# Conditioned transformer layer: rotary causal attention, LoRA and top-two mixture of experts

A Trainium2 kernel in raw Bass, and a series of changes to it. Each change is traced through the code, then its result is given.

The kernel runs five engine streams under one block, and semaphores alone order them. SP loads weights and per-batch data, and the Scalar engine makes the float32r high part of most operands. The Vector or Pool engine subtracts to get the low part, and the Tensor engine multiplies high by high, high by low and low by high. Ten `fuse(n)` calls, which build the fused weights in `fused_w` and `lora_g`, are interleaved with the first two batches and pass through the PSUM banks `x_ps` and `c_ps` to `split_fused(n)` on the Scalar and then the Vector engine. The `ROUNDS` loop then overlaps conditioning, scores, context and expert work of neighbouring batches in eight shared PSUM banks.

## The inputs

The reference program's inputs, by name, type and shape:

~~~text
x: float32 [8, 128, 512]
itok_B_3_7: int32 [8]
itok_B_0_2: int32 [8]
L0_cond_weight: float32 [8, 512, 512]
L0_attn_Wq: float32 [512, 512]
L0_attn_Wk: float32 [512, 128]
L0_attn_Wv: float32 [512, 128]
L0_attn_Wo: float32 [512, 512]
L0_attn_cos: float32 [512, 16]
L0_attn_sin: float32 [512, 16]
L0_cond2_W: float32 [512, 512]
L0_cond2_lora_A: float32 [5, 512, 32]
L0_cond2_lora_B_w: float32 [512, 32]
L0_ffn_W_base: float32 [512, 512]
L0_ffn_b_base: float32 [512]
L0_ffn_W_router: float32 [8, 512]
L0_ffn_A: float32 [8, 16, 512]
L0_ffn_B: float32 [8, 512, 16]
~~~

## The kernel

This version passes the check below. Parts that the changes do not touch are left out, as marked.

~~~python
from contextlib import ExitStack
import concourse.bass as bass
from concourse import mybir
ALU = mybir.AluOpType
ACT = mybir.ActivationFunctionType
AX_X = mybir.AxisListType.X
AX_XY = mybir.AxisListType.XY
F32 = mybir.dt.float32
F32R = mybir.dt.float32r
U32 = mybir.dt.uint32
I32 = mybir.dt.int32
BF16 = mybir.dt.bfloat16
P = 128
MASKED = -3.0e38
def build_program(nc, x, x_t, cond_ids, lora_ids, cond_w_t, w_q, w_kv, w_o, cos, sin, w2, lora_a, lora_b,
                  base_t, base_bias, router_t, experts_a_t, experts_b, out):
    BATCH, T, D = x.shape
    assert T == P
    KT = D // P
    HD = cos.shape[1]
    KV = w_kv.shape[1] // 2
    GROUPS = KV // HD
    PER = D // KV
    HEADS = GROUPS * PER
    PAIRS = GROUPS // 2
    TILE = 2 * HD
    assert KV == P and TILE == 32 and PAIRS == 4 and PER == 4
    EXPERTS = router_t.shape[1]
    RANK = experts_a_t.shape[1] // EXPERTS
    LR = lora_a.shape[2]
    GATES = EXPERTS + EXPERTS * RANK
    NCOND, NLORA = cond_w_t.shape[0], lora_a.shape[0]
    QK = D + KV
    QKV = D + 2 * KV
    FFN = GATES + D
    HALF = FFN // 2
    LEFT = D - HALF
    SCORE_SCALE = float(HD) ** -0.5
    LORA_SCALE = 16 / 32
    MOE_SCALE = 32 / 16
    with ExitStack() as ctx:
        def sb(name, shape, dt=F32):
            return ctx.enter_context(nc.sbuf_tensor(name, shape, dt))
        def sem(name):
            return ctx.enter_context(nc.semaphore(name))
        assert P // LR == 4
        LOW_X, LOW_B, LOW_A = 1, 2, 3
        class Pair:
            def __init__(self, hi, lo):
                self.hi, self.lo = hi, lo
        def pair(name, shape):
            return Pair(sb(name + "_hi", shape, F32R), sb(name + "_lo", shape, F32R))
        bank = [ctx.enter_context(nc.psum_tensor(f"bank{i}", [P, 512], F32)) for i in range(8)]
        s_ps = bank[0:4]
        c_ps, d_ps, x_ps, y_ps = bank[4:8]
        SIDE = slice(D - P, D)
# ... lines 57 to 65 left out
        def part(at, size):
            return shared[:, at:at + KT * size].rearrange("p (k n) -> p k n", k=KT)
# ... lines 68 to 168 left out
                                                      sem("out_ready"))
        FUSED = 2 * (KT + 1)
        ctx_ps = lambda r, e: ((c_ps, s_ps[0]) if r == LAST else (y_ps, c_ps) if r == LAST - 1 else (c_ps, d_ps))[e]
        attn_ps = lambda r: s_ps[1] if r == LAST else y_ps if r == LAST - 1 else x_ps
        max_ps = lambda t: d_ps if t == LAST else c_ps
        left_ps = lambda r: s_ps[2] if r == LAST else c_ps
        base_ps = lambda r: s_ps[0] if r == LAST else c_ps
        right_ps = lambda r: s_ps[3] if r == LAST else x_ps
        fused_cols = (slice(0, HALF), slice(HALF, FFN))
        fused_ps = lambda n: (c_ps if n % 2 and n < 8 else x_ps)[:, 0:HALF]
        four_times = lambda t: t[:, :, :].unsqueeze(2).broadcast_to([P, KT, P // LR, LR])
        f32 = lambda ap: ap.bitcast(F32)
        flat = lambda t: t[:, :, :].rearrange("p a b -> p (a b)")
        ROUNDS = range(1, BATCH - 1)
        LAST = BATCH - 1
        batch = lambda b: 0 <= b < BATCH
        tile_rows = lambda j: slice(j * TILE, (j + 1) * TILE)
        block = ctx.enter_context(nc.Block())
        @block.sync
        def _(sp):
            def load_condition(g):
                n = sp.value_load(ids[0:1, g:g + 1], min_val=0, max_val=NCOND - 1)
                if g == 1:
                    sp.wait_ge(cond_lo_first, KT)
                else:
                    sp.wait_ge(cond_lo, KT * (g - 1))
                sp.wait_ge(xt_lo, g)
# ... lines 196 to 209 left out
            def store(q):
                sp.wait_ge(out_ready, q + 1)
                sp.dma_start(out[q:q + 1, :, :].rearrange("a s d -> s (a d)"), out_sb[:, :]).then_inc(out_free, 16)
            stage_qkv = stage_a[:, :].rearrange("p (k n) -> p k n", k=KT)
            stage_ffn = stage_d[:, :].rearrange("p (k n) -> p k n", k=KT)
            def first_loads():
                sp.dma_start(ids[0:1, 0:BATCH], cond_ids.rearrange("(a n) -> a n", a=1)).then_inc(ids_in, 16)
                sp.dma_start(ids[0:1, BATCH:2 * BATCH], lora_ids.rearrange("(a n) -> a n", a=1)).then_inc(ids_in, 16)
                sp.dma_start(xt_raw[:, :, :], x_t[0:1, :, :].rearrange("a (k p) s -> p (a k) s", p=P)
                             ).then_inc(xt_in, 16)
                sp.dma_start(lora_b_raw[:, :, :], lora_b.rearrange("(k p) r -> p k r", p=P)).then_inc(lb_in, 16)
                for src, at in ((router_t, 0), (experts_a_t, EXPERTS)):
                    sp.dma_start(stage_ffn[:, :, at:at + src.shape[1]], src.rearrange("(k p) n -> p k n", p=P)
                                 ).then_inc(ffn_in, 16)
                sp.wait_ge(ids_in, 32)
                n = sp.value_load(ids[0:1, 0:1], min_val=0, max_val=NCOND - 1)
                for k in range(KT):
                    sp.dma_start(cond_raw[:, k:k + 1, :], cond_w_t[bass.ds(n, 1), k * P:(k + 1) * P, :]
                                 .rearrange("a p o -> p a o")).then_inc(cond_first_in[k], 16)
                for k in range(KT):
                    sp.dma_start(stage_ffn[:, k, GATES:FFN], base_t[k * P:(k + 1) * P, :]).then_inc(base_in[k], 16)
                for k in range(KT):
                    sp.dma_start(stage_b[:, k * D:(k + 1) * D], w2[k * P:(k + 1) * P, :]).then_inc(w2_in[k], 16)
                for k in range(KT):
# ... lines 234 to 237 left out
            def later_weights():
                sp.dma_start(bias_row[:, :], base_bias.partition_broadcast(P)).then_inc(bias_in, 16)
                sp.dma_start(stage_c[:, :], experts_b).then_inc(b_in, 16)
                sp.wait_ge(w2_lo, KT)
                sp.dma_start(stage_b[:, :].rearrange("p (k n) -> p k n", k=KT),
                             w_o.rearrange("(k p) n -> p k n", p=P)).then_inc(o_in, 16)
# ... lines 244 to 262 left out
        def _(pool):
            def tables():
                pool.memset(ident[:, :], 0.0).then_inc(zeroed, 1)
                pool.memset(causal[:, :], 0.0).then_inc(zeroed, 1)
                pool.memset(later[:, :, :], 0.0).then_inc(zeroed, 1)
                pool.wait_ge(zeroed, 3)
                pool.affine_select(out=ident[:, :], in_=ident[:, :], compare_op=ALU.not_equal, fill=1.0, base=0,
                                   pattern=[[-1, P]], channel_multiplier=1).then_inc(tables_made, 1)
                pool.affine_select(out=causal[:, :], in_=causal[:, :], compare_op=ALU.is_ge, fill=MASKED,
                                   base=0, pattern=[[-1, P]], channel_multiplier=1).then_inc(tables_made, 1)
                for j in range(PAIRS):
                    pool.wait_ge(tables_made, 2 + j)
                    pool.affine_select(out=later[tile_rows(j), :, :], in_=later[tile_rows(j), :, :],
                                       compare_op=ALU.is_ge, fill=MASKED, base=0, pattern=[[-TILE, PAIRS], [1, P]],
                                       channel_multiplier=-1).then_inc(tables_made, 1)
                pool.wait_ge(tables_made, 2 + PAIRS)
                for i in range(2):
                    for e in range(2):
                        pool.memset(v_ones[i][e][:, :, 1, :], 1.0).then_inc(zeroed, 1)
                pool.memset(max_cols[:, :, 2:4, :], 0.0).then_inc(zeroed, 1)
                pool.iota(expert_no[:, :], [[1, EXPERTS]], base=0, channel_multiplier=0,
                          allow_small_or_imprecise_dtypes=True).then_inc(zeroed, 1)
                pool.memset(out_sb[:, :], 0.0).then_inc(out_free, 16)
            def split_xt(g):
                pool.wait_ge(xt_hi, g + 1)
                pool.tensor_tensor(xt.lo[:, :, :], xt_raw[:, :, :], f32(xt.hi[:, :, :]), ALU.subtract
                                   ).then_inc(xt_lo, 1)
            def split_condition(g, k):
                pool.wait_ge(cond_hi, KT * g + k + 1)
                pool.tensor_tensor(cond_w.lo[:, k, :], cond_raw[:, k, :], f32(cond_w.hi[:, k, :]), ALU.subtract
                                   ).then_inc(cond_lo, 1)
            def split_output():
                for k in range(KT):
                    pool.wait_ge(o_hi, k + 1)
                    pool.tensor_tensor(o_w.lo[:, k, :], stage_b[:, k * D:(k + 1) * D], f32(o_w.hi[:, k, :]),
                                       ALU.subtract).then_inc(o_lo, 1)
            def split_experts():
                pool.wait_ge(b_hi, 1)
                pool.tensor_tensor(moe_b.lo, stage_c[:, :], f32(moe_b.hi), ALU.subtract).then_inc(b_lo, 1)
            def split_a(b):
                pool.wait_ge(a_hi, b + 1)
                pool.tensor_tensor(lora_aw[:, :, LOW_A, :], a_raw[:, :, :], f32(lora_aw[:, :, 0, :]), ALU.subtract
                                   ).then_inc(a_lo, 1)
            def add_rotated(f, multiplied, at, w):
                pool.wait_ge(multiplied, f + 1)
                pool.tensor_tensor(qk[:, at:at + w], rope_a[:, at:at + w], rope_b[:, at:at + w], ALU.add
                                   ).then_inc(qk_ready, 1)
            def add_bias(r):
                if r == 0:
                    pool.wait_ge(bias_in, 16)
                pool.wait_ge(x1_ready, r + 1)
                if r > 0:
                    pool.wait_ge(out_ready, r)
                pool.tensor_tensor(x1_bias[:, :], x1[:, :], bias_row[:, :], ALU.add).then_inc(x1b_ready, 1)
            tables()
            split_xt(0)
# ... lines 319 to 322 left out
                add_rotated(f, rope_q, 0, D)
                split_condition(f + 1, 2)
                split_condition(f + 1, 3)
                split_xt(f + 1)
            for t in ROUNDS:
                f, r, g = t + 1, t - 1, t + 2
                prep = batch(f) and batch(g)
                if t == 1:
                    split_output()
                    split_experts()
                if prep:
                    split_condition(g, 0)
                    split_condition(g, 1)
                if batch(r):
                    split_a(r)
                if prep:
                    split_condition(g, 2)
                if batch(f):
                    add_rotated(f, rope_k, D, KV)
# ... lines 342 to 351 left out
        def _(act):
            def copy(out, in_, scale=1.0):
                return nc.scalar.activation(out, in_, ACT.Copy, scale=scale)
            def split_xt(g):
                act.wait_ge(xt_in, 16 * (g + 1))
                copy(flat(xt.hi), flat(xt_raw)).then_inc(xt_hi, 1)
            def split_condition(g, ks):
                for k in ks:
                    if g == 0:
                        act.wait_ge(cond_first_in[k], 16)
                    else:
                        act.wait_ge(cond_in, 16 * g)
                    copy(cond_w.hi[:, k, :], cond_raw[:, k, :]).then_inc(cond_hi, 1)
            def split_qkv(k):
                act.wait_ge(qkv_in[k], 32)
                copy(qkv_w.hi[:, k, :], stage_a[:, k * QKV:(k + 1) * QKV]).then_inc(qkv_hi, 1)
            def split_rank():
                act.wait_ge(lb_in, 16)
                copy(lora_bw.hi[:, :, :, :], four_times(lora_b_raw)).then_inc(lb_hi, 1)
            def split_second(k):
                act.wait_ge(w2_in[k], 16)
                copy(w2_w.hi[:, k, :], stage_b[:, k * D:(k + 1) * D]).then_inc(w2_hi, 1)
            def split_ffn(k):
                act.wait_ge(ffn_in, 32)
                act.wait_ge(base_in[k], 16)
                copy(ffn_w.hi[:, k, :], stage_d[:, k * FFN:(k + 1) * FFN]).then_inc(ffn_hi, 1)
            def split_fused(n):
                act.wait_ge(fused, n + 1)
                to = lora_g[:, fused_cols[n % 2]] if n < 2 else fused_w.hi[:, n // 2 - 1, fused_cols[n % 2]]
                copy(to, fused_ps(n)).then_inc(fused_hi, 1)
            def split_output():
                act.wait_ge(o_in, 16)
                act.wait_ge(fused, FUSED)
                for k in range(KT):
                    copy(o_w.hi[:, k, :], stage_b[:, k * D:(k + 1) * D]).then_inc(o_hi, 1)
                act.wait_ge(b_in, 16)
                copy(moe_b.hi, stage_c[:, :]).then_inc(b_hi, 1)
            def split_a(b):
                act.wait_ge(a_in, 16 * (b + 1))
                copy(lora_aw[:, :, 0:LOW_A, :], a_raw[:, :, :].unsqueeze(2).broadcast_to([P, KT, LOW_A, LR])
                     ).then_inc(a_hi, 1)
            def exp_top(q):
                act.wait_ge(gating, 6 * q + 4)
                nc.scalar.activation(top_exp[:, :], top_less[:, :], ACT.Exp).then_inc(top_exped, 1)
            def copy_c(f):
                act.wait_ge(c_done, f + 1)
                copy(turn[:, :], y_ps[:, :]).then_inc(c_copied, 1)
            def split_hidden(q):
                act.wait_ge(ht_done, q + 1)
                copy(hidden_t.hi, d_ps[:, SIDE]).then_inc(ht_hi, 1)
            def split_c(f):
                act.wait_ge(ct_done, f + 1)
                copy(flat(c_t.hi), y_ps[:, :]).then_inc(ct_hi, 1)
            def spread_maxima(t):
                if t > 0:
                    act.wait_ge(scored_t, 8 * t)
                act.wait_ge(max_t, t + 1)
                for p in range(PER):
                    last = copy(max_rows[:, p, :], max_ps(t)[:, SIDE], own_p[:, p:p + 1])
                last.then_inc(max_spread, 1)
            def split_context(r):
                act.wait_ge(ctx_normed, r + 1)
                copy(flat(ctx_t.hi), ctx_n[:, :]).then_inc(ctx_hi, 1)
            def copy_v(f):
                act.wait_ge(kv_done, f + 1)
                if f == 0:
                    act.wait_ge(zeroed, 9)
                v = d_ps[:, KV:2 * KV].rearrange("s (j e d) -> s j e d", e=2, d=HD)
                for e in range(2):
                    copy(v_ones[f % 2][e][:, :, 0, :], v[:, :, e, :]).then_inc(v_ready, 1)
            def split_qk(f):
                act.wait_ge(qkt_done, f + 1)
                if f == 0:
                    act.wait_ge(owns_made, 3)
                for e in range(2):
                    copy(k_pad[f % 2].hi[:, e, :], d_ps[:, SIDE], own_e[:, e:e + 1]).then_inc(k_hi, 1)
                copy(flat(q_t[f % 2].hi), y_ps[:, :], SCORE_SCALE).then_inc(q_hi, 1)
            def exp_scores(t, e):
                if t == 0:
                    act.wait_ge((qkv_lo, ffn_lo)[e], KT)
                if t > 0:
                    act.wait_ge(ctx_done, 2 * t - 1 + e)
                for j in range(PAIRS):
                    act.wait_ge(scored_t, 8 * t + PAIRS * e + j + 1)
                    nc.scalar.activation(probs_t[e][j], s_ps[j][:, :], ACT.Exp).then_inc(exped, 1)
            def split_x1(r):
                act.wait_ge(x1t_done, r + 1)
                copy(flat(x1_t.hi), attn_ps(r)[:, :]).then_inc(x1t_hi, 1)
            def split_low(r):
                act.wait_ge(low_done, r + 1)
                copy(low_t, d_ps[:, 0:P], LORA_SCALE).then_inc(low_hi, 1)
            split_xt(0)
            split_rank()
# ... lines 445 to 455 left out
            split_qkv(1)
            split_fused(1)
            split_qkv(2)
            split_qkv(3)
            split_fused(2)
            split_fused(3)
            split_condition(1, range(2))
            copy_v(0)
            split_condition(1, range(2, KT))
            split_fused(4)
            split_xt(1)
            split_fused(5)
            split_qk(0)
            split_fused(6)
            copy_c(1)
            split_fused(7)
            split_c(1)
            split_condition(2, range(KT))
            split_xt(2)
            copy_v(1)
            spread_maxima(0)
            exp_scores(0, 0)
            split_qk(1)
            split_fused(8)
            exp_scores(0, 1)
            split_fused(9)
            split_a(0)
            split_output()
            for t in ROUNDS:
                f, r, q, g = t + 1, t - 1, t - 2, t + 2
                prep = batch(f) and batch(g)
                if batch(q):
                    exp_top(q)
                if batch(f):
                    copy_c(f)
# ... lines 491 to 532 left out
        def _(dve):
            def low_of(lo, value, hi):
                return nc.vector.tensor_tensor(lo, value, f32(hi), ALU.subtract)
            def owns():
                dve.wait_ge(tables_made, 1)
                nc.vector.tensor_reduce(own_e[:, :], ident[:, :].rearrange("r (j e d) -> r e j d", e=2, d=HD), AX_XY,
                                        ALU.add).then_inc(owns_made, 1)
# ... lines 540 to 545 left out
                for e in range(2):
                    nc.vector.tensor_copy(pick_max[e][:, :], own_max[:, e:e + 1].broadcast_to([P, P])
                                          ).then_inc(owns_made, 1)
                dve.wait_ge(tables_made, 2 + PAIRS)
                nc.vector.tensor_copy(ident_b[:, :], ident[:, :]).then_inc(owns_made, 1)
                nc.vector.tensor_copy(later_b[:, :, :], later[:, :, :]).then_inc(owns_made, 1)
            def split_condition(k):
                dve.wait_ge(cond_hi, k + 1)
                low_of(cond_w.lo[:, k, :], cond_raw[:, k, :], cond_w.hi[:, k, :]).then_inc(cond_lo_first, 1)
            def split_qkv(k):
                dve.wait_ge(qkv_hi, k + 1)
                low_of(qkv_w.lo[:, k, :], stage_a[:, k * QKV:(k + 1) * QKV], qkv_w.hi[:, k, :]).then_inc(qkv_lo, 1)
            def sign_sin():
                dve.wait_ge(tables_in, 32)
                nc.vector.tensor_scalar(rope_sin[:, 0:HD // 2], rope_sin[:, 0:HD // 2], -1.0, None, ALU.mult
                                        ).then_inc(sin_signed, 1)
            def split_rank():
                dve.wait_ge(lb_hi, 1)
                low_of(lora_bw.lo[:, :, :, :], four_times(lora_b_raw), lora_bw.hi[:, :, :, :]).then_inc(lb_lo, 1)
            def split_second(k):
                dve.wait_ge(w2_hi, k + 1)
                low_of(w2_w.lo[:, k, :], stage_b[:, k * D:(k + 1) * D], w2_w.hi[:, k, :]).then_inc(w2_lo, 1)
            def split_ffn(k):
                dve.wait_ge(ffn_hi, k + 1)
                low_of(ffn_w.lo[:, k, :], stage_d[:, k * FFN:(k + 1) * FFN], ffn_w.hi[:, k, :]).then_inc(ffn_lo, 1)
            def split_fused(n):
                dve.wait_ge(fused_hi, n + 1)
                cols = fused_cols[n % 2]
                if n < 2:
                    rows = slice(LOW_B * LR, (LOW_B + 1) * LR)
                    low_of(lora_g[rows, cols], fused_ps(n)[rows, :], lora_g[rows, cols]).then_inc(fused_lo, 1)
                else:
                    low_of(fused_w.lo[:, n // 2 - 1, cols], fused_ps(n), fused_w.hi[:, n // 2 - 1, cols]
                           ).then_inc(fused_lo, 1)
            def maxima(t, p):
                dve.wait_ge(scored, PER * t + (2 if p < 2 else PER))
                if t > 0 or p > 1:
                    dve.wait_ge(maxed, HEADS * t + 2 * PAIRS * (p - 1))
                nc.vector.memset(waited[0:1, p:p + 1], 0.0)
                for j in range(PAIRS):
                    for e in range(2):
                        at = (p % 2) * 2 * P + e * P
                        nc.vector.tensor_tensor_reduce(thrown[:, p % 2, j, e, :], s_ps[j][:, at:at + P], causal[:, :], -1.0,
                                                       -MASKED, ALU.add, ALU.min,
                                                       neg_max[:, j, 2 * p + e:2 * p + e + 1]).then_inc(maxed, 1)
            def split_maxima(t):
                if t > 0:
                    dve.wait_ge(max_t, t)
                dve.wait_ge(maxed, HEADS * (t + 1))
                nc.vector.tensor_copy(max_cols[:, :, 0, :].bitcast(F32R), neg_max[:, :, :]).then_inc(max_split, 1)
                dve.wait_ge(max_split, 2 * t + 1)
                nc.vector.tensor_tensor(max_cols[:, :, 1, :], neg_max[:, :, :], max_cols[:, :, 0, :], ALU.subtract
                                        ).then_inc(max_split, 1)
            def turn_context(r, e):
                dve.wait_ge(ctx_done, 2 * r + e + 1)
                if r > 0:
                    dve.wait_ge(ctx_scaled, 2 * r - 1 + e)
                nc.vector.transpose(turned[e][:, :, :, :].rearrange("q b s d -> q (b s d)"), ctx_ps(r, e)[:, :]
                                    ).then_inc(ctx_turned, 1)
# ... lines 605 to 613 left out
            def turn_back(r):
                dve.wait_ge(ctx_scaled, 2 * (r + 1))
                if r > 0:
                    dve.wait_ge(ctx_lo, r)
                nc.vector.transpose(ctx_n[:, :], scaled[:, :, :, :].rearrange("q b e d -> q (b e d)")
                                    ).then_inc(ctx_normed, 1)
            def split_context(r):
                dve.wait_ge(ctx_hi, r + 1)
                low_of(flat(ctx_t.lo), ctx_n[:, :], flat(ctx_t.hi)).then_inc(ctx_lo, 1)
            def split_c(f):
                dve.wait_ge(ct_hi, f + 1)
                low_of(flat(c_t.lo), y_ps[:, :], flat(c_t.hi)).then_inc(ct_lo, 1)
            def rotate(f, src, at, n):
                half = HD // 2
# ... lines 628 to 635 left out
            def rotate_q(f):
                dve.wait_ge(q_done, f + 1)
                if f == 0:
                    dve.wait_ge(sin_signed, 1)
                else:
                    dve.wait_ge(qkt_done, f)
                rotate(f, y_ps, 0, D // HD).then_inc(rope_q, 1)
            def rotate_k(f):
                dve.wait_ge(v_ready, 2 * (f + 1))
                if f == 0:
                    dve.wait_ge(sin_signed, 1)
                else:
                    dve.wait_ge(qkt_done, f)
                rotate(f, d_ps, D, GROUPS).then_inc(rope_k, 1)
            def split_k(f):
                dve.wait_ge(k_hi, 2 * (f + 1))
                for e in range(2):
                    nc.vector.scalar_tensor_tensor(k_pad[f % 2].lo[:, e, :], d_ps[:, SIDE], own_e[:, e:e + 1],
                                                   f32(k_pad[f % 2].hi[:, e, :]), ALU.mult, ALU.subtract
                                                   ).then_inc(k_lo, 1)
            def split_q(f):
                dve.wait_ge(q_hi, f + 1)
                nc.vector.scalar_tensor_tensor(flat(q_t[f % 2].lo), y_ps[:, :], SCORE_SCALE,
                                               f32(flat(q_t[f % 2].hi)), ALU.mult, ALU.subtract).then_inc(q_lo, 1)
            def add_x(r):
                dve.wait_ge(attn_done, r + 1)
                dve.wait_ge(x_in, 16 * (r + 1))
                if r > 0:
                    dve.wait_ge(x1b_ready, r)
                nc.vector.tensor_tensor(x1[:, :], attn_ps(r)[:, :], x_nat[:, :], ALU.add).then_inc(x1_ready, 1)
            def split_x1(r):
                dve.wait_ge(x1t_hi, r + 1)
                low_of(flat(x1_t.lo), attn_ps(r)[:, :], flat(x1_t.hi)).then_inc(x1t_lo, 1)
            def split_low(r):
                dve.wait_ge(low_hi, r + 1)
                rows = slice(LOW_X * LR, (LOW_X + 1) * LR)
                nc.vector.scalar_tensor_tensor(low_t[rows, :], d_ps[rows, 0:P], LORA_SCALE, f32(low_t[rows, :]),
                                               ALU.mult, ALU.subtract).then_inc(low_lo, 1)
            def choose_experts(q):
                n = 6 * q
                dve.wait_ge(gates_done, q + 1)
                nc.vector.tensor_copy(gates[:, :], left_ps(q)[:, 0:GATES]).then_inc(gating, 1)
                dve.wait_ge(gating, n + 1)
                nc.vector.tensor_reduce(neg_top[:, :], gates[:, 0:EXPERTS], AX_X, ALU.max, negate=True
# ... lines 680 to 687 left out
            def add_x_base(q):
                dve.wait_ge(x1b_ready, q + 1)
                nc.vector.tensor_tensor(x1_bias[:, 0:LEFT], base_ps(q)[:, GATES:HALF], x1_bias[:, 0:LEFT], ALU.add
                                        ).then_inc(x_base_added, 1)
            def gate_hidden(q):
                n = 6 * q
                dve.wait_ge(top_exped, q + 1)
                nc.vector.tensor_reduce(top_sum[:, :], top_exp[:, :], AX_X, ALU.add).then_inc(hidden_ready, 1)
                dve.wait_ge(hidden_ready, n + 1)
                nc.vector.reciprocal(top_inv[:, :], top_sum[:, :]).then_inc(hidden_ready, 1)
                dve.wait_ge(hidden_ready, n + 2)
                nc.vector.tensor_scalar(top_w[:, :], top_exp[:, :], top_inv[:, 0:1], MOE_SCALE, ALU.mult, ALU.mult
                                        ).then_inc(hidden_ready, 1)
                dve.wait_ge(hidden_ready, n + 3)
                dve.wait_ge(gating, n + 6)
                for i in range(2):
                    last = nc.vector.tensor_scalar(pick[:, i, :], expert_no[:, :], top_no[:, i:i + 1],
                                                   top_w[:, i:i + 1], ALU.is_equal, ALU.mult)
                last.then_inc(hidden_ready, 1)
                dve.wait_ge(hidden_ready, n + 4)
                nc.vector.tensor_tensor(gate[:, :], pick[:, 0, :], pick[:, 1, :], ALU.add).then_inc(hidden_ready, 1)
                dve.wait_ge(hidden_ready, n + 5)
                nc.vector.tensor_tensor(hidden[:, :].rearrange("s (e n) -> s e n", n=RANK),
                                        gates[:, EXPERTS:GATES].rearrange("s (e n) -> s e n", n=RANK),
                                        gate[:, :].unsqueeze(2).broadcast_to([P, EXPERTS, RANK]), ALU.mult
                                        ).then_inc(hidden_ready, 1)
            def split_hidden(q):
                dve.wait_ge(ht_hi, q + 1)
                low_of(hidden_t.lo, d_ps[:, SIDE], hidden_t.hi).then_inc(ht_lo, 1)
            def add_out(q):
                dve.wait_ge(ffn_done, q + 1)
                dve.wait_ge(x_base_added, q + 1)
                dve.wait_ge(out_free, 16 * (q + 1))
                nc.vector.tensor_tensor(out_sb[:, LEFT:], right_ps(q)[:, 0:HALF], x1_bias[:, LEFT:], ALU.add)
                nc.vector.tensor_tensor(out_sb[:, 0:LEFT], right_ps(q)[:, HALF:D], x1_bias[:, 0:LEFT], ALU.add
                                        ).then_inc(out_ready, 1)
# ... lines 724 to 738 left out
            sign_sin()
            split_fused(2)
            split_fused(3)
            rotate_k(0)
            rotate_q(0)
            split_fused(4)
            split_fused(5)
            split_k(0)
            split_q(0)
            split_fused(6)
            dve.wait_ge(tables_made, 2)
            maxima(0, 0)
            maxima(0, 1)
            split_fused(7)
            split_c(1)
            maxima(0, 2)
            maxima(0, 3)
            split_maxima(0)
            rotate_k(1)
            rotate_q(1)
            split_k(1)
            split_q(1)
            split_fused(8)
            split_fused(9)
            for t in ROUNDS:
                f, r, q = t + 1, t - 1, t - 2
                if batch(q):
                    choose_experts(q)
                    add_x_base(q)
                if batch(t):
                    maxima(t, 0)
                if batch(q):
                    gate_hidden(q)
                if batch(t):
                    maxima(t, 1)
                if batch(q):
                    split_hidden(q)
                if batch(r):
                    turn_context(r, 0)
                if batch(f):
                    split_c(f)
                if batch(r):
                    scale_context(r, 0)
                if batch(t):
                    maxima(t, 2)
                if batch(r):
                    turn_context(r, 1)
                if batch(t):
                    maxima(t, 3)
# ... lines 788 to 841 left out
            split_low(LAST)
            choose_experts(LAST)
            gate_hidden(LAST)
            dve.wait_ge(base_done, 1)
            add_x_base(LAST)
            split_hidden(LAST)
            add_out(LAST)
        @block.tensor
        def _(pe):
            def with_high(out, lhs, rhs, cols):
                for k in range(KT):
                    nc.tensor.matmul(out, lhs.hi[:, k, :], rhs.hi[:, k, cols], start=(k == 0), stop=False)
                    nc.tensor.matmul(out, lhs.hi[:, k, :], rhs.lo[:, k, cols], start=False, stop=False)
            def with_low(out, lhs, rhs, cols, last=True):
                for k in range(KT):
                    mm = nc.tensor.matmul(out, lhs.lo[:, k, :], rhs.hi[:, k, cols], start=False,
                                          stop=(last and k == KT - 1))
                return mm
            def transposes(out, tile):
                for k in range(KT):
                    mm = nc.tensor.transpose(out[:, k * P:(k + 1) * P], tile[:, k * P:(k + 1) * P], ident[:, :])
                return mm
            passes = lambda a, b: ((a.hi, b.hi), (a.hi, b.lo), (a.lo, b.hi))
            def score(t, p):
                if p == 0:
                    pe.wait_ge(k_lo, 2 * (t + 1))
                    pe.wait_ge(q_lo, t + 1)
                    if t > 0:
                        pe.wait_ge(exped, 8 * t)
                elif p == 2:
                    pe.wait_ge(maxed, HEADS * t + HEADS // 2)
                at = (p % 2) * 2 * P
                for n, (query, key) in enumerate(passes(q_t[t % 2], k_pad[t % 2])):
                    for j in range(PAIRS):
                        mm = nc.tensor.matmul(s_ps[j][:, at:at + 2 * P], query[tile_rows(j), p, :],
                                              key[tile_rows(j), :, :], start=(n == 0), stop=(n == 2))
                mm.then_inc(scored, 1)
            def transpose_maxima(t):
                pe.wait_ge(max_split, 2 * (t + 1))
                if t == 0:
                    pe.wait_ge(fused_lo, 8)
                if 0 < t < LAST:
                    pe.wait_ge(ctx_turned, 2 * t - 1)
                nc.tensor.transpose(max_ps(t)[:, SIDE], max_cols[:, :, :, :].rearrange("t j i h -> t (j i h)"), ident[:, :]
                                    ).then_inc(max_t, 1)
            def score_t(t, e):
                if e == 0:
                    pe.wait_ge(maxed, HEADS * (t + 1))
                    if t == 0:
                        pe.wait_ge(owns_made, 7)
                for j in range(PAIRS):
                    if e == 1:
                        pe.wait_ge(exped, 8 * t + j + 1)
                    for b in range(PAIRS):
                        nc.tensor.matmul(s_ps[j][tile_rows(b), :], ident_b[tile_rows(j), tile_rows(j)],
                                         later_b[tile_rows(j), b, :].unsqueeze(1).broadcast_to([TILE, PER, P]),
                                         start=True, stop=False)
                for key, query in passes(k_pad[t % 2], q_t[t % 2]):
                    for j in range(PAIRS):
                        nc.tensor.matmul(s_ps[j][:, :], key[tile_rows(j), e, :], query[tile_rows(j), :, :],
                                         start=False, stop=False)
                if e == 0:
                    pe.wait_ge(max_spread, t + 1)
                for j in range(PAIRS):
                    nc.tensor.matmul(s_ps[j][:, :], pick_max[e][tile_rows(j), :], max_rows[tile_rows(j), :, :],
                                     start=False, stop=True).then_inc(scored_t, 1)
            def context(r, e):
                if e == 0:
                    pe.wait_ge(v_ready, 2 * (r + 1))
                    if r == LAST:
                        pe.wait_ge(ctx_turned, 2 * r)
# ... lines 913 to 941 left out
            def transpose_c(f):
                pe.wait_ge(c_copied, f + 1)
                if f == 0:
                    pe.wait_ge(tables_made, 1)
                transposes(y_ps, turn).then_inc(ct_done, 1)
            def project_q(f):
                pe.wait_ge(ct_lo, f + 1)
                if f == 0:
                    pe.wait_ge(qkv_lo, KT)
                with_high(y_ps[:, :], c_t, qkv_w, slice(0, D))
                with_low(y_ps[:, :], c_t, qkv_w, slice(0, D)).then_inc(q_done, 1)
            def project_kv(f):
                if f > 1:
                    pe.wait_ge(ctx_turned, 2 * (f - 1))
                with_high(d_ps[:, 0:2 * KV], c_t, qkv_w, slice(D, QKV))
                with_low(d_ps[:, 0:2 * KV], c_t, qkv_w, slice(D, QKV)).then_inc(kv_done, 1)
            def transpose_qk(f):
                pe.wait_ge(qk_ready, 2 * (f + 1))
                nc.tensor.transpose(d_ps[:, SIDE], qk[:, D:QK], ident[:, :])
                transposes(y_ps, qk).then_inc(qkt_done, 1)
# ... lines 962 to 973 left out
            def transpose_x1(r):
                pe.wait_ge(x1_ready, r + 1)
                transposes(attn_ps(r), x1).then_inc(x1t_done, 1)
            def project_low(r):
# ... lines 978 to 990 left out
                mm.then_inc(low_done, 1)
            def project_ffn(r, n, to, part=slice(0, HALF)):
                cols = slice(n * HALF + part.start, n * HALF + part.stop)
                if r == 0:
                    pe.wait_ge(fused_lo, FUSED)
                if n == 1 and r == LAST - 1:
                    pe.wait_ge(out_ready, r)
# ... lines 998 to 1003 left out
            def transpose_hidden(q):
                pe.wait_ge(hidden_ready, 6 * (q + 1))
                if q == LAST - 2:
                    pe.wait_ge(max_spread, BATCH)
                nc.tensor.transpose(d_ps[:, SIDE], hidden[:, :], ident[:, :]).then_inc(ht_done, 1)
            def finish_ffn(q):
                pe.wait_ge(b_lo, 1)
                pe.wait_ge(ht_hi, q + 1)
                for to, cols, first in ((right_ps(q)[:, 0:HALF], slice(LEFT, D), False),
                                        (right_ps(q)[:, HALF:D], slice(0, LEFT), True)):
                    nc.tensor.matmul(to, hidden_t.hi, moe_b.hi[:, cols], start=first, stop=False)
                    nc.tensor.matmul(to, hidden_t.hi, moe_b.lo[:, cols], start=False, stop=False)
                    if not first:
                        pe.wait_ge(ht_lo, q + 1)
                    mm = nc.tensor.matmul(to, hidden_t.lo, moe_b.hi[:, cols], start=False, stop=True)
                mm.then_inc(ffn_done, 1)
            def fuse(n):
                if n == 0:
                    pe.wait_ge(lb_lo, 1)
                if n == 2:
                    pe.wait_ge(w2_lo, KT)
                if n >= 2:
                    pe.wait_ge(fused_lo, n - 1 if n < FUSED - 1 else n)
                cols = fused_cols[n % 2]
                for k in range(KT):
                    if n == 0:
                        pe.wait_ge(ffn_lo, k + 1)
                    if n < 2:
                        hi, lo = (w[:, k, :, :].rearrange("p a r -> p (a r)") for w in (lora_bw.hi, lora_bw.lo))
                    else:
                        rows = slice((n // 2 - 1) * P, n // 2 * P)
                        hi, lo = w2_w.hi[:, k, rows], w2_w.lo[:, k, rows]
                    nc.tensor.matmul(fused_ps(n), hi, ffn_w.hi[:, k, cols], start=(k == 0), stop=False)
                    nc.tensor.matmul(fused_ps(n), hi, ffn_w.lo[:, k, cols], start=False, stop=False)
                    mm = nc.tensor.matmul(fused_ps(n), lo, ffn_w.hi[:, k, cols], start=False, stop=(k == KT - 1))
                mm.then_inc(fused, 1)
            def keep_busy(n):
                for _ in range(n):
                    nc.tensor.matmul(d_ps[:, 0:D - P], ident_b[:, :], later_b[:, 0:PAIRS - 1, :], start=True, stop=True)
            condition(0)
            transpose_c(0)
            fuse(0)
            fuse(1)
            fuse(2)
            fuse(3)
            project_q(0)
            project_kv(0)
            fuse(4)
            fuse(5)
            transpose_qk(0)
            fuse(6)
            score(0, 0)
            score(0, 1)
            condition(1)
            fuse(7)
            transpose_c(1)
            score(0, 2)
            score(0, 3)
            project_q(1)
            project_kv(1)
            transpose_maxima(0)
            score_t(0, 0)
            fuse(8)
            transpose_qk(1)
            score_t(0, 1)
            fuse(9)
            score(1, 0)
            score(1, 1)
            for t in ROUNDS:
                f, r, q = t + 1, t - 1, t - 2
                if batch(f):
                    condition(f)
                if batch(r):
                    if t == 1:
                        pe.wait_ge(fused_lo, FUSED)
                    context(r, 0)
                if batch(q):
# ... lines 1081 to 1138 left out
            project_low(LAST)
            project_ffn(LAST, 0, left_ps(LAST), slice(0, GATES)).then_inc(gates_done, 1)
            project_ffn(LAST, 0, base_ps(LAST), slice(GATES, HALF)).then_inc(base_done, 1)
            project_ffn(LAST, 1, right_ps(LAST))
            transpose_hidden(LAST)
            finish_ffn(LAST)
def kernel(x, itok_B_3_7, itok_B_0_2, L0_cond_weight, L0_attn_Wq, L0_attn_Wk, L0_attn_Wv, L0_attn_Wo, L0_attn_cos,
# ... lines 1146 to 1152 left out
    D = a["x"].shape[2]
    HD = a["L0_attn_cos"].shape[1]
    KV = a["L0_attn_Wk"].shape[1]
    GROUPS, PER = KV // HD, D // KV
# ... lines 1157 to 1178 left out
    aps = {n: nc.dram_tensor(n, v.shape, mybir.dt.from_np(v.dtype), kind="ExternalInput").ap()
           for n, v in arrays.items()}
    out = nc.dram_tensor("out", a["x"].shape, F32, kind="ExternalOutput").ap()
# ... lines 1182 to 1185 left out
~~~

## The check

Each version is built for the chip and then run in the instruction-level simulator with its race detector on. The run must end, and the outputs must be finite and agree with the reference within bounds. A version can fail by a data race (a PSUM bank conflict among them), a semaphore race, a deadlock, NaN or inf, wrong values, a read of memory that it has not written, or a refusal by the build. The simulator fills memory that was never written with NaN and refuses most reads of bytes that still belong to an earlier tile.

## Change 1, to the kernel above

~~~diff
--- before.py
+++ after.py
@@ -175,7 +175,7 @@
         base_ps = lambda r: s_ps[0] if r == LAST else c_ps
         right_ps = lambda r: s_ps[3] if r == LAST else x_ps
         fused_cols = (slice(0, HALF), slice(HALF, FFN))
-        fused_ps = lambda n: (c_ps if n % 2 and n < 8 else x_ps)[:, 0:HALF]
+        fused_ps = lambda n: (x_ps, c_ps)[n % 2][:, 0:HALF]
         four_times = lambda t: t[:, :, :].unsqueeze(2).broadcast_to([P, KT, P // LR, LR])
         f32 = lambda ap: ap.bitcast(F32)
         flat = lambda t: t[:, :, :].rearrange("p a b -> p (a b)")
@@ -296,9 +296,6 @@
                     pool.wait_ge(o_hi, k + 1)
                     pool.tensor_tensor(o_w.lo[:, k, :], stage_b[:, k * D:(k + 1) * D], f32(o_w.hi[:, k, :]),
                                        ALU.subtract).then_inc(o_lo, 1)
-            def split_experts():
-                pool.wait_ge(b_hi, 1)
-                pool.tensor_tensor(moe_b.lo, stage_c[:, :], f32(moe_b.hi), ALU.subtract).then_inc(b_lo, 1)
             def split_a(b):
                 pool.wait_ge(a_hi, b + 1)
                 pool.tensor_tensor(lora_aw[:, :, LOW_A, :], a_raw[:, :, :], f32(lora_aw[:, :, 0, :]), ALU.subtract
@@ -329,7 +326,6 @@
                 prep = batch(f) and batch(g)
                 if t == 1:
                     split_output()
-                    split_experts()
                 if prep:
                     split_condition(g, 0)
                     split_condition(g, 1)
@@ -577,6 +573,9 @@
                 else:
                     low_of(fused_w.lo[:, n // 2 - 1, cols], fused_ps(n), fused_w.hi[:, n // 2 - 1, cols]
                            ).then_inc(fused_lo, 1)
+            def split_experts():
+                dve.wait_ge(b_hi, 1)
+                low_of(moe_b.lo, stage_c[:, :], moe_b.hi).then_inc(b_lo, 1)
             def maxima(t, p):
                 dve.wait_ge(scored, PER * t + (2 if p < 2 else PER))
                 if t > 0 or p > 1:
@@ -760,6 +759,7 @@
             split_q(1)
             split_fused(8)
             split_fused(9)
+            split_experts()
             for t in ROUNDS:
                 f, r, q = t + 1, t - 1, t - 2
                 if batch(q):
@@ -1063,8 +1063,8 @@
             project_kv(1)
             transpose_maxima(0)
             score_t(0, 0)
+            transpose_qk(1)
             fuse(8)
-            transpose_qk(1)
             score_t(0, 1)
             fuse(9)
             score(1, 0)
~~~

The change alternates `fused_ps` between `x_ps` and `c_ps` for every `n`, moves `split_experts` from the Pool engine to the Vector engine, and issues `transpose_qk(1)` before `fuse(8)`. Two things are to be checked: whether `c_ps` is free of `spread_maxima(0)` reads when `fuse(9)` writes it, and whether the Vector engine's wait on `b_hi` can be met before its rounds begin.

`max_ps(0)` is `c_ps`: `transpose_maxima(0)` writes that bank and `spread_maxima(0)` makes four copies from it, the last of which raises `max_spread` to 1. On the Tensor engine `score_t(0, 0)` holds `pe.wait_ge(max_spread, t + 1)` and stands ahead of `fuse(9)`. The Scalar engine's queue is strict FIFO (the Trainium skill, "PSUM — Partial Sum Buffer"), so the last copy covers the other three. The readers of `fuse(7)` are covered by the wait for 8 in `transpose_maxima(0)`, and `context(0, 0)` starts only at `fused_lo` 10. The bank is free for `fuse(9)`.

`b_hi` is raised by the Scalar engine's `split_output()`, after `fused` at 10 and the loads `o_in` and `b_in`. `later_weights` holds `w_o` on `w2_lo` at 4, which `fuse(2)` already needs. `fused` reaches 10 with `fuse(9)`, which waits for `fused_lo` at 9, and the ninth increment is `split_fused(8)`, ahead of `split_experts()`. `transpose_qk(1)` needs `rotate_k(1)` and `rotate_q(1)`, also ahead of it. Nothing in this chain needs the Vector engine's rounds.

Verdict: it passes the check.

Result: the version passed the check.

## Change 2, on top of change 1

~~~diff
--- before.py
+++ after.py
@@ -466,15 +466,15 @@
             copy_c(1)
             split_fused(7)
             split_c(1)
+            split_fused(8)
             split_condition(2, range(KT))
             split_xt(2)
+            split_fused(9)
             copy_v(1)
             spread_maxima(0)
             exp_scores(0, 0)
             split_qk(1)
-            split_fused(8)
             exp_scores(0, 1)
-            split_fused(9)
             split_a(0)
             split_output()
             for t in ROUNDS:
@@ -750,15 +750,15 @@
             maxima(0, 1)
             split_fused(7)
             split_c(1)
+            split_fused(8)
             maxima(0, 2)
             maxima(0, 3)
             split_maxima(0)
+            split_fused(9)
             rotate_k(1)
             rotate_q(1)
             split_k(1)
             split_q(1)
-            split_fused(8)
-            split_fused(9)
             split_experts()
             for t in ROUNDS:
                 f, r, q = t + 1, t - 1, t - 2
@@ -879,7 +879,7 @@
             def transpose_maxima(t):
                 pe.wait_ge(max_split, 2 * (t + 1))
                 if t == 0:
-                    pe.wait_ge(fused_lo, 8)
+                    pe.wait_ge(fused_lo, 10)
                 if 0 < t < LAST:
                     pe.wait_ge(ctx_turned, 2 * t - 1)
                 nc.tensor.transpose(max_ps(t)[:, SIDE], max_cols[:, :, :, :].rearrange("t j i h -> t (j i h)"), ident[:, :]
@@ -1023,7 +1023,7 @@
                 if n == 2:
                     pe.wait_ge(w2_lo, KT)
                 if n >= 2:
-                    pe.wait_ge(fused_lo, n - 1 if n < FUSED - 1 else n)
+                    pe.wait_ge(fused_lo, n - 1)
                 cols = fused_cols[n % 2]
                 for k in range(KT):
                     if n == 0:
@@ -1059,14 +1059,14 @@
             transpose_c(1)
             score(0, 2)
             score(0, 3)
+            fuse(8)
             project_q(1)
             project_kv(1)
+            fuse(9)
             transpose_maxima(0)
             score_t(0, 0)
             transpose_qk(1)
-            fuse(8)
             score_t(0, 1)
-            fuse(9)
             score(1, 0)
             score(1, 1)
             for t in ROUNDS:
~~~

The change moves `fuse(8)`, `fuse(9)` and their `split_fused` calls earlier, raises the `fused_lo` wait in `transpose_maxima(0)` to 10, and makes `fuse(9)` wait for 8. Two things are to be checked: whether `fused_lo` at 8 means that `c_ps` has been fully read before `fuse(9)` overwrites it, and whether `fused_lo` can reach 10 without anything that follows `transpose_maxima(0)`.

With `(x_ps, c_ps)[n % 2]`, the call before `fuse(9)` on `c_ps` is `fuse(7)`. The Vector engine adds 1 to `fused_lo` per `split_fused(n)`, in the order of `n`, so 8 means that `split_fused(7)` is complete there. That subtraction waited for `fused_hi` at 8, which the Scalar engine's copy of the same result raises. Both reads of `c_ps` are over. `transpose_maxima(0)`, which also writes `c_ps`, now follows `fuse(9)` and waits for 10.

`fuse(8)` and `fuse(9)` stand ahead of `transpose_maxima(0)` and wait for 7 and 8. `score(0, 2)` ahead of them needs `maxed` at 16 from `maxima(0, 0)` and `maxima(0, 1)`; `project_q(1)` needs `ct_lo` at 2 from `split_c(1)`. Both precede `split_fused(8)` on the Vector engine. Its `maxima(0, 2)` needs `scored` at 4, which `score(0, 3)` raises ahead of `fuse(8)`. The Scalar engine reaches `split_fused(9)` past `split_condition(2, range(KT))` and `split_xt(2)`, which wait on load counts. SP's `load_condition(2)` waits for `cond_lo` at 4 and `xt_lo` at 2, raised by Pool's splits for batch 1, whose inputs come from calls ahead of `split_fused(8)`; `spread_maxima(0)` stands behind `split_fused(9)`. So 10 is reached.

Verdict: it passes the check.

Result: the version passed the check.

## Change 3, on top of change 1

~~~diff
--- before.py
+++ after.py
@@ -175,7 +175,7 @@
         base_ps = lambda r: s_ps[0] if r == LAST else c_ps
         right_ps = lambda r: s_ps[3] if r == LAST else x_ps
         fused_cols = (slice(0, HALF), slice(HALF, FFN))
-        fused_ps = lambda n: (x_ps, c_ps)[n % 2][:, 0:HALF]
+        fused_ps = lambda n: (c_ps if n % 2 and n < 8 else x_ps)[:, 0:HALF]
         four_times = lambda t: t[:, :, :].unsqueeze(2).broadcast_to([P, KT, P // LR, LR])
         f32 = lambda ap: ap.bitcast(F32)
         flat = lambda t: t[:, :, :].rearrange("p a b -> p (a b)")
~~~

The change restores the earlier `fused_ps`, so `fuse(9)` and `split_fused(9)` use `x_ps` instead of `c_ps`. Two things are to be checked: whether the `fused_lo` wait in `fuse(9)` covers both reads of `x_ps` by `split_fused(8)`, and whether the order of `transpose_qk(1)`, `fuse(8)` and `score_t(0, 1)` lets the Scalar and Vector engines reach `split_fused(8)`.

`FUSED` is 10, so for `n` = 9 the expression `n - 1 if n < FUSED - 1 else n` gives 9. The Vector engine raises `fused_lo` once per `split_fused(n)` in the order 0 to 9, and the ninth increment belongs to `split_fused(8)`. That subtraction reads `x_ps` and starts only at `fused_hi` 9, which the Scalar engine's copy from `x_ps` raises on completion. When `fuse(9)` writes `x_ps`, both reads are over.

On the Tensor engine the order is `score_t(0, 0)`, `transpose_qk(1)`, `fuse(8)`, `score_t(0, 1)`, `fuse(9)`. `transpose_qk(1)` needs `qk_ready` at 4, fed by `rotate_k(1)` and `rotate_q(1)`, which precede `split_fused(8)` on the Vector engine. It raises `qkt_done` to 2, and the Scalar engine's `split_qk(1)` passes. That feeds `split_k(1)` and `split_q(1)`. `fuse(8)` needs only 7, so `fused` reaches 9 and both engines run `split_fused(8)`. `score_t(0, 1)` waits for `exped` from `exp_scores(0, 0)`, ahead of these copies, so `fuse(9)` is reached.

Verdict: it passes the check.

Result: the version passed the check.

## Change 4, on top of change 3

~~~diff
--- before.py
+++ after.py
@@ -1023,7 +1023,7 @@
                 if n == 2:
                     pe.wait_ge(w2_lo, KT)
                 if n >= 2:
-                    pe.wait_ge(fused_lo, n - 1 if n < FUSED - 1 else n)
+                    pe.wait_ge(fused_lo, n - 1)
                 cols = fused_cols[n % 2]
                 for k in range(KT):
                     if n == 0:
~~~

The change makes every `fuse(n)` from 2 on wait for `fused_lo` at `n - 1`, which lowers the wait of `fuse(9)` from 9 to 8. Two things are to be checked: whether the bank given by `fused_ps` for `fuse(8)` still alternates safely under `n - 1`, and whether both `split_fused(8)` reads of `x_ps` are complete before `fuse(9)` writes it.

`fused_ps(8)` is `x_ps`, last written by `fuse(6)`. `fuse(8)` waits for 7, and the seventh increment of `fused_lo` is `split_fused(6)` on the Vector engine, which itself waited for the Scalar engine's copy through `fused_hi` at 7. Both reads are over, so `fuse(8)` is safe.

For `n` = 9 the test `n % 2 and n < 8` is false, so `fuse(9)` also writes `x_ps`. Its wait is now 8, which `split_fused(7)` satisfies and `transpose_maxima(0)` has already seen. `score_t(0, 1)`, between the two calls, waits for `exped` at 1 to 4. Those counts come from `exp_scores(0, 0)`, which the Scalar engine runs before `split_qk(1)` and `split_fused(8)`.

The Scalar engine's copy of `x_ps` in `split_fused(8)` begins once `fused` is 9, and no wait on the Tensor engine up to `fuse(9)` depends on it. `fuse(9)` begins with `start=(k == 0)` on the same columns and partitions while that copy may still be reading them. The Trainium skill, "PSUM — Partial Sum Buffer", calls two engines in one bank and quadrant a collision, so `x_ps` has a data race.

Verdict: it fails with a data race.

Result: the version failed with a data race.

~~~text
PsumBankConflict: PSUM bank conflict (core 0): PE WRITE(bank6) and the earlier Activation READ(bank6) both use PSUM bank 6, partitions 0-31, and nothing orders them: the earlier instruction is Activation instruction #59 and engine PE is only synchronized with Activation instructions through #55. Two engines may not access one 2048-byte PSUM bank within the same 32-partition quadrant at the same time, reads included and whether or not their bytes overlap (here partitions 0-127 on Activation and 0-127 on PE): the bank is one single-ported RAM per partition and the hardware does not arbitrate. On trn2 the NEFF runs to completion and NRT reports TRAINIUM_NC_ERROR_TYPE_PSUM_COLLISION (NRT_EXEC_COMPLETED_WITH_ERR, code 1004), a colliding read can return corrupted data and a colliding Activation or DVE write is mostly dropped; measured for every pairing of a PE write, an Activation read or write and a DVE read or write in one block, clean across quadrants and across banks. Order the two with a semaphore wait, or put them on different banks. (neuron-cc's scheduler fences such pairs, in a pass concourse does not run; Tile serializes the accesses to each PSUM bank.)
[cut]
~~~

## Change 5, on top of change 2

~~~diff
--- before.py
+++ after.py
@@ -759,7 +759,8 @@
             rotate_q(1)
             split_k(1)
             split_q(1)
-            split_experts()
+            split_fused(8)
+            split_fused(9)
             for t in ROUNDS:
                 f, r, q = t + 1, t - 1, t - 2
                 if batch(q):
~~~

The change replaces the Vector engine's call of `split_experts` with second calls of `split_fused(8)` and `split_fused(9)`. Two things are to be checked: whether `x_ps` and `c_ps` still hold the results of `fuse(8)` and `fuse(9)` when the second calls read them, and whether `b_lo` still reaches the 1 that `finish_ffn` waits for, with `moe_b.lo` written.

The first `split_fused(9)` on the Vector engine takes `fused_lo` to 10. The second calls wait for `fused_hi` at 9 and 10, which have been met already, and read `x_ps` and `c_ps` again after `split_q(1)`. In round 1 the Tensor engine runs `context(0, 0)` into `ctx_ps(0, 0)`, which is `c_ps`, behind `pe.wait_ge(fused_lo, FUSED)`. The count of 10 comes from the first calls. `score(1, 0)` ahead of it asks for `k_lo` at 4 and `q_lo` at 2, raised by `split_k(1)` and `split_q(1)`, also before the second calls. Nothing makes the Tensor engine's write of `c_ps` wait for the second `split_fused(9)` read. Two engines can be in the same bank and quadrants, and the read can find context sums: a data race.

The replaced call was the only `split_experts()`, so `moe_b.lo` is never written and `b_lo` stays 0. `finish_ffn` would stop at `pe.wait_ge(b_lo, 1)`. That stop would come later, since no `finish_ffn` stands before the rounds and `context(0, 0)` comes right after `condition(2)` in the first.

Verdict: it fails with a data race.

Result: the version failed with a data race.

~~~text
PsumBankConflict: PSUM bank conflict (core 0): PE WRITE(bank4) and the earlier DVE READ(bank4) both use PSUM bank 4, partitions 0-31, and nothing orders them: the earlier instruction is DVE instruction #127 and engine PE is only synchronized with DVE instructions through #125. Two engines may not access one 2048-byte PSUM bank within the same 32-partition quadrant at the same time, reads included and whether or not their bytes overlap (here partitions 0-127 on DVE and 0-31 on PE): the bank is one single-ported RAM per partition and the hardware does not arbitrate. On trn2 the NEFF runs to completion and NRT reports TRAINIUM_NC_ERROR_TYPE_PSUM_COLLISION (NRT_EXEC_COMPLETED_WITH_ERR, code 1004), a colliding read can return corrupted data and a colliding Activation or DVE write is mostly dropped; measured for every pairing of a PE write, an Activation read or write and a DVE read or write in one block, clean across quadrants and across banks. Order the two with a semaphore wait, or put them on different banks. (neuron-cc's scheduler fences such pairs, in a pass concourse does not run; Tile serializes the accesses to each PSUM bank.)
[cut]
~~~
